# A change to a kernel

A Trainium2 kernel in raw Bass. Each change is traced through the code before it is run; then its result is given, and at the end why.

## The inputs

From the reference program:

~~~python
kernel_name = 'mk_hybrid_d2_jaxref_r8_632e92'
~~~

The reference program's inputs, by name, type and shape:

~~~text
L0_attn_a_X: float32 [2, 1024, 256]
L0_attn_a_Wq: float32 [256, 512]
L0_attn_a_Wk: float32 [256, 256]
L0_attn_a_Wv: float32 [256, 256]
L0_attn_a_Wo: float32 [512, 256]
L0_attn_b_Wq: float32 [256, 256]
L0_attn_b_Wk: float32 [256, 64]
L0_attn_b_Wv: float32 [256, 64]
L0_attn_b_Wproj: float32 [256, 256]
L0_ffn_W1: float32 [512, 256]
L0_ffn_b1: float32 [512]
L0_ffn_W2: float32 [512, 512]
L0_ffn_b2: float32 [512]
L0_ffn_W3: float32 [256, 512]
L0_ffn_b3: float32 [256]
L1_attn_a_Wq: float32 [256, 512]
L1_attn_a_Wk: float32 [256, 128]
L1_attn_a_Wv: float32 [256, 64]
L1_attn_a_Wo: float32 [256, 256]
L1_attn_a_lq1: float32 [16, 16]
L1_attn_a_lq2: float32 [16, 16]
L1_attn_a_lk1: float32 [16, 16]
L1_attn_a_lk2: float32 [16, 16]
L1_attn_a_rms_w: float32 [16]
L1_attn_b_Wq: float32 [256, 256]
L1_attn_b_Wk: float32 [256, 256]
L1_attn_b_Wv: float32 [256, 256]
L1_attn_b_Wo: float32 [256, 256]
L1_attn_b_Wbeta: float32 [256, 16]
L1_attn_b_ln_w: float32 [16, 16]
L1_attn_b_ln_b: float32 [16, 16]
L1_attn_b_Wg1: float32 [256, 16]
L1_attn_b_Wg2: float32 [16, 256]
L1_attn_b_norm_w: float32 [256]
L1_ffn_gate_W_packed: int32 [2048, 128]
L1_ffn_gate_scales: float32 [2048, 8]
L1_ffn_up_W_packed: int32 [2048, 128]
L1_ffn_up_scales: float32 [2048, 8]
L1_ffn_down_W_packed: int32 [256, 1024]
L1_ffn_down_scales: float32 [256, 64]
~~~

## The kernel

This version passes the check below. Parts that the changes do not touch are left out, as marked.

~~~python
from contextlib import ExitStack
import concourse.bass as bass
import numpy as np
from concourse import mybir
F32 = mybir.dt.float32
BF16 = mybir.dt.bfloat16
I32 = mybir.dt.int32
ALU = mybir.AluOpType
ACT = mybir.ActivationFunctionType
AX = mybir.AxisListType
ds = bass.ds
P = 128
B, T, C = 2, 1024, 256
TOK = B * T
TILES = TOK // P
BT = T // P
KC = C // P
QB = 512
# ... lines 19 to 32 left out
def load_and_constants(nc, m, x_d):
    ph = Phase(nc, "init")
    x_loaded, filled, made = ph.sem("x_loaded"), ph.sem("filled"), ph.sem("made")
    with nc.Block() as block:
# ... lines 37 to 41 left out
        def _(pool):
            pool.memset(m.ident[:], 0.0).then_inc(filled, 1)
            pool.memset(m.later_k[:], 0.0).then_inc(filled, 1)
# ... lines 45 to 47 left out
            pool.affine_select(out=m.ident[:], in_=m.ident[:], compare_op=ALU.not_equal, fill=1.0, base=0,
                               pattern=[[-1, P]], channel_multiplier=1).then_inc(made, 1)
            pool.affine_select(out=m.later_k[:], in_=m.later_k[:], compare_op=ALU.is_ge, fill=NEG, base=0,
# ... lines 51 to 56 left out
        def _(dve):
            dve.wait_ge(made, 1)
            dve.tensor_copy(m.ident_b[:], m.ident[:]).then_inc(made, 1)
    ph.close()
def norm_transpose(nc, m, tag, interleave=False):
# ... lines 62 to 67 left out
    inverse, normed, turned, copied = ph.sem("inverse"), ph.sem("normed"), ph.sem("turned"), ph.sem("copied")
    with nc.Block() as block:
        @block.vector
        def _(dve):
# ... lines 72 to 77 left out
            dve.tensor_scalar(rstd[:], mv[:, :, 1], 1e-5, None, ALU.add).then_inc(var_eps, 1)
            dve.wait_ge(root, 1)
            dve.reciprocal(rstd[:], rstd[:]).then_inc(inverse, 1)
            dve.wait_ge(inverse, 1)
# ... lines 82 to 95 left out
        def _(pe):
            for q in range(TILES // 4):
                pe.wait_ge(normed, 4 * q + 4)
                for c in range(KC):
                    for t in range(4):
                        src = xn[:, 4 * q + t, c::2] if interleave else xn[:, 4 * q + t, c * P:(c + 1) * P]
                        last = pe.transpose(m.ps[:, 2 * q + c, t * P:(t + 1) * P], src, m.ident[:])
                    last.then_inc(turned, 1)
    ph.close()
def project_rope(nc, m, tag, w_d, tiles, wv_d, kv, hd, vpad, cos_d, sin_d, scr, v_sb):
# ... lines 106 to 121 left out
    with nc.Block() as block:
        @block.sync
        def _(sp):
# ... lines 125 to 132 left out
            for par in range(2):
                sp.wait_ge(stored[par], 16 * (len(items) // 2))
# ... lines 135 to 167 left out
        def _(pool):
            for n in range(len(items)):
# ... lines 170 to 173 left out
                pool.tensor_tensor(r[:, a, :], tc[:, a, :], ts[:, a, :], ALU.add).then_inc(summed, 1)
# ... lines 175 to 196 left out
HG = 4
GB = 16 // HG
def pipelined(e, ops, per, iters, lead=8):
    def slot(i, s, end):
        for lag, fn in ops:
            if 0 <= s - lag < end:
                fn(i, s - lag)
    assert max(lag for lag, _ in ops) < lead <= per
    for s in range(lead):
        slot(0, s, per)
    with e.Fori(0, iters - 1) as i:
        for s in range(lead, per + lead):
            slot(i, s, per + lead)
    for s in range(lead, per + max(lag for lag, _ in ops)):
        slot(iters - 1, s, per)
def wait(e, sem, i, each, k):
    if isinstance(i, int):
        if i * each + k > 0:
            e.wait_ge(sem, i * each + k)
    else:
        assert k > 0
        e.wait_ge(sem, i * each + k)
def attention(nc, m, tag, scr, v_sb, wo_d, hd, kv_in_group, q_rows, scale, softcap):
    ph = Phase(nc, tag)
    plain = not softcap
# ... lines 222 to 224 left out
    aug = 3 if plain else 0
    ER = 3
    wo = ph.sb("wo", [P, GB, C])
    q_st = ph.sb("q_st", [rows + aug, 2, HG, stacks, T], BF16)
    k_st = ph.sb("k_st", [rows + aug, 2, kv_in_group, stacks, T], BF16)
    v_st = ph.sb("v_st", [P, 2, BT, kv_in_group, 32])
    e = ph.sb("e", [P, ER, HG, QB])
    rz = ph.sb("rz", [P, QB])
    y = ph.sb("y", [P, QB])
    if plain:
        q_row = ph.sb("q_row", [rows, 2, HG, T], BF16)
        k_row = ph.sb("k_row", [rows, 2, T], BF16)
        y_raw = ph.sb("y_raw", [P, QB])
        nm = ph.sb("nm", [P, HG, BT])
        nm_two = ph.sb("nm_two", [P, HG, 2, 4])
        nmT = ph.sb("nmT", [HG * BT, P])
        nmp = ph.sb("nmp", [HG * BT, 3, P], BF16)
        spread = ph.sb("spread", [P, P])
    else:
        ones = ph.sb("ones", [P, 32])
    wo_loaded, ones_set = ph.sem("wo_loaded"), ph.sem("ones_set")
    staged, row_staged = [ph.sem("staged0"), ph.sem("staged1")], [ph.sem("row_staged0"), ph.sem("row_staged1")]
    s_ready = [ph.sem("s_ready0"), ph.sem("s_ready1")]
    s_read = [ph.sem("s_read0"), ph.sem("s_read1")]
    exped, masked, weighed = ph.sem("exped"), ph.sem("masked"), ph.sem("weighed")
    raw_copied, z_spread = ph.sem("raw_copied"), ph.sem("z_spread")
    inverse, y_scaled, o_ready, o_added = ph.sem("inverse"), ph.sem("y_scaled"), ph.sem("o_ready"), ph.sem("o_added")
    row_scores, row_max, max_turned = ph.sem("row_scores"), ph.sem("row_max"), ph.sem("max_turned")
    max_step, max_staged = ph.sem("max_step"), ph.sem("max_staged")
    steps = [(qb, kt) for qb in range(T // QB) for kt in range((qb + 1) * QB // P)]
    NS, NQ = len(steps), T // QB
    PER, ITERS = 2 * NS, B * GB // 2
    ends = {s: qb for s, (qb, kt) in enumerate(steps) if kt == (qb + 1) * QB // P - 1}
    share = HG // kv_in_group
    N_DMA, SPLIT = 13, 6
    PIECES = 12
    lo_of = lambda qb, kt: max(kt * P - qb * QB, 0)
    def place(u):
        g, s = u // NS, u % NS
        return g, g % 2, s, *steps[s], lo_of(*steps[s])
    def piece(n):
        h, r = n // PIECES, n % PIECES
        if r < 4:
            return h, r, 0, (r + 1) * P, None
        t, c = 4 + (r - 4) // 2, (r - 4) % 2
        return h, t, c * QB, QB if c == 0 else (t - 3) * P, c
    with nc.Block() as block:
        @block.sync
        def _(sp):
            sp.dma_start(wo[:], wo_d.rearrange("(j p) n -> p j n", p=P)).then_inc(wo_loaded, 16)
            def stage(g):
                b, j, par = g // GB, g % GB, g % 2
                tok = slice(b * T, (b + 1) * T)
                for n in range(6):
                    row, st = (n % per) * hd, n // per
                    sp.dma_start(q_st[row:row + hd, par, :, st, :],
                                 scr[Q_PARTS[n], j * HG * hd:(j + 1) * HG * hd, tok]
                                 .rearrange("(h d) t -> d h t", d=hd)).then_inc(staged[par], 16)
                    k0 = q_rows + j * kv_in_group * hd
                    sp.dma_start(k_st[row:row + hd, par, :, st, :],
                                 scr[K_PARTS[n], k0:k0 + kv_in_group * hd, tok]
                                 .rearrange("(h d) t -> d h t", d=hd)).then_inc(staged[par], 16)
                sp.dma_start(v_st[:, par, :, :, :], v_sb[:, b * BT:(b + 1) * BT,
                                                         j * kv_in_group:(j + 1) * kv_in_group, :]).then_inc(staged[par], 16)
            def stage_rows(g):
                b, j, par = g // GB, g % GB, g % 2
                tok = slice(b * T, (b + 1) * T)
                for n in range(6):
                    sp.dma_start(q_row[n * hd:(n + 1) * hd, par, :, :],
                                 scr[Q_PARTS[n], j * HG * hd:(j + 1) * HG * hd, tok]
                                 .rearrange("(h d) t -> d h t", d=hd)).then_inc(row_staged[par], 16)
                    k0 = q_rows + j * hd
                    sp.dma_start(k_row[n * hd:(n + 1) * hd, par, :],
                                 scr[K_PARTS[n], k0:k0 + hd, tok]).then_inc(row_staged[par], 16)
            if plain:
                stage_rows(0)
                stage_rows(1)
            for g in range(B * GB):
                if g >= 2:
                    sp.wait_ge(weighed, (g - 1) * NS)
                stage(g)
                if plain:
                    sp.wait_ge(max_step, SPLIT * (g + 1))
                    for s in range(3):
                        sp.dma_start(q_st[rows + s:rows + s + 1, g % 2, :, 0, :], nmp[:, s, :]).then_inc(max_staged, 16)
                    if g + 2 < B * GB:
                        stage_rows(g + 2)
        @block.tensor
        def _(pe):
            pe.wait_ge(ones_set, 3 if plain else 1)
            pe.wait_ge(wo_loaded, 16)
            def row_piece(k):
                def run(i, u):
                    g, par, s, *_ = place(u)
                    n = 4 * s + k
# ... lines 320 to 330 stand in the diff
            def turn_maxima(i, u):
# ... lines 332 to 339 stand in the diff
                    if s == 0 and p == 0:
                        pe.wait_ge(staged[par], i * (16 * N_DMA) + (g // 2 + 1) * 16 * N_DMA)
                        if plain:
                            pe.wait_ge(max_staged, i * 96 + (g + 1) * 48)
                    wait(pe, s_read[p], i, PER, u)
                    for h in (2 * p, 2 * p + 1):
                        for st in range(stacks):
                            last = pe.matmul(m.ps[:, h, lo:QB], k_st[:, par, h // share, st, kt * P:(kt + 1) * P],
                                             q_st[:, par, h, st, qb * QB + lo:(qb + 1) * QB],
                                             start=(st == 0), stop=(st == stacks - 1))
                        if plain and kt * P >= qb * QB:
                            last = pe.matmul(m.ps[:, h, lo:lo + P], m.ident_b[:], m.later_q[:],
                                             start=False, stop=True, skip_group_check=True)
                    last.then_inc(s_ready[p], 1)
                return run
            def weigh(i, u):
                g, par, s, qb, kt, lo = place(u)
                wait(pe, exped, i, PER, u + 1)
                if kt * P >= qb * QB and not plain:
                    wait(pe, masked, i, 2 * BT, g * BT + kt + 1)
                if kt == 0:
                    wait(pe, raw_copied if plain else y_scaled, i, 2 * NQ, g * NQ + qb)
                for h in range(HG):
                    last = pe.matmul(m.ps[32 * h:32 * h + 32, 4, lo:QB], v_st[:, par, kt, h // share, :],
                                     e[:, u % ER, h, lo:QB], start=(kt == 0), stop=(s in ends))
                if not plain:
                    for h in range(HG):
                        last = pe.matmul(m.ps[32 * h:32 * h + 32, 5, lo:QB], ones[:], e[:, u % ER, h, lo:QB],
                                         start=(kt == 0), stop=(s in ends))
                last.then_inc(weighed, 1)
            def spread_z(i, u):
# ... lines 371 to 380 stand in the diff
                    if s not in ends:
                        return
                    bank = 7 if plain else 6 + half
                    wait(pe, y_scaled, i, 2 * NQ, g * NQ + qb + 1)
                    wait(pe, o_added, i, 4 * NQ, 2 * (g * NQ + qb) + half - (0 if plain else 1))
                    j = (i % 2) * 2 + g if isinstance(i, int) else (i + g // 2) % 2 * 2 + par
                    w = wo[:, j % GB, :] if isinstance(i, int) else wo[:, ds(j, 1), :].rearrange("p o c -> p (o c)")
                    for t in range(2):
                        q = (2 * half + t) * P
                        last = pe.matmul(m.ps[:, bank, t * C:(t + 1) * C], y[:, q:q + P], w, start=True, stop=True)
                    last.then_inc(o_ready, 1)
                return run
            if plain:
                pipelined(pe, [(1, turn_maxima), (0, row_piece(0)), (15, scores(0)), (0, row_piece(1)), (15, scores(1)), (0, row_piece(2)),
                               (17, weigh), (0, row_piece(3)), (18, spread_z),
                               (19, project(0)), (20, project(1))], PER, ITERS, lead=23)
            else:
                pipelined(pe, [(0, scores(0)), (0, scores(1)), (2, weigh), (3, project(0)), (4, project(1))], PER, ITERS)
        @block.scalar
        def _(act):
            def from_scores(i, u):
                g, par, s, qb, kt, lo = place(u)
                wait(act, weighed, i, PER, u - ER + 1)
                for p in range(2):
                    wait(act, s_ready[p], i, PER, u + 1)
                    src, dst = m.ps[:, 2 * p:2 * p + 2, lo:QB], e[:, u % ER, 2 * p:2 * p + 2, lo:QB]
                    if softcap:
                        act.activation(dst, src, ACT.Tanh, scale=scale / softcap).then_inc(s_read[p], 1)
                    else:
                        act.activation(dst, src, ACT.Exp, scale=scale).then_inc(s_read[p], 1)
            def exponential(i, u):
                g, par, s, qb, kt, lo = place(u)
                wait(act, s_read[1], i, PER, u + 1)
                tile = e[:, u % ER, :, lo:QB]
                act.activation(tile, tile, ACT.Exp, scale=softcap).then_inc(exped, 1)
            def signal(i, u):
                wait(act, s_read[1], i, PER, u + 1)
                act.sem_inc(exped, 1)
            def copy_raw(i, u):
                g, par, s, qb, *_ = place(u)
                if s in ends:
                    wait(act, weighed, i, PER, u + 1)
                    wait(act, y_scaled, i, 2 * NQ, g * NQ + qb)
                    act.copy(y_raw[:], m.ps[:, 4, :]).then_inc(raw_copied, 1)
            if plain:
                pipelined(act, [(15, from_scores), (15, signal), (17, copy_raw)], PER, ITERS, lead=23)
            else:
                pipelined(act, [(0, from_scores), (1, exponential)], PER, ITERS)
        @block.gpsimd
        def _(pool):
            if plain:
                pool.memset(k_st[rows:rows + aug, :, :, :, :], 1.0).then_inc(ones_set, 1)
                pool.wait_ge(ones_set, 1)
                pool.memset(spread[:], 0.0).then_inc(ones_set, 1)
                pool.wait_ge(ones_set, 2)
                sel = spread[:].rearrange("p (h r) -> p h r", r=32)
                pool.affine_select(out=sel, in_=sel, compare_op=ALU.not_equal, fill=1.0, base=-16,
                                   pattern=[[-32, HG], [0, 32]], channel_multiplier=1).then_inc(ones_set, 1)
            else:
                pool.memset(ones[:], 1.0).then_inc(ones_set, 1)
                def mask(i, u):
                    g, par, s, qb, kt, lo = place(u)
                    if kt * P >= qb * QB:
                        wait(pool, exped, i, PER, u + 1)
                        tile = e[:, u % ER, :, lo:lo + P]
                        pool.tensor_tensor(tile, tile, m.keep[:, None, :].to_broadcast([P, HG, P]),
                                           ALU.mult).then_inc(masked, 1)
                pipelined(pool, [(1, mask)], PER, ITERS)
        @block.vector
        def _(dve):
            def maxima(i, u):
                g, par, s, *_ = place(u)
                for k in range(4):
                    h, t, key, keys, c = piece(4 * s + k)
                    if 4 * s + k == 0:
# ... lines 456 to 462 stand in the diff
                    return
                step = lambda k: wait(dve, max_step, i, 2 * SPLIT, g * SPLIT + k)
                wait(dve, row_max, i, 4 * PER, 4 * u + 4)
# ... lines 466 to 472 stand in the diff
                dve.tensor_tensor(nmT[:], nmT[:], nmp[:, 0, :], ALU.subtract).then_inc(max_step, 1)
                step(4)
                dve.tensor_copy(nmp[:, 1, :], nmT[:]).then_inc(max_step, 1)
                step(5)
                dve.tensor_tensor(nmp[:, 2, :], nmT[:], nmp[:, 1, :], ALU.subtract).then_inc(max_step, 1)
            def normalise(i, u):
                g, par, s, qb, *_ = place(u)
                if s not in ends:
                    return
                n = g * NQ + qb
                if plain:
# ... lines 484 to 490 stand in the diff
            def add(half):
                def run(i, u):
                    g, par, s, qb, *_ = place(u)
                    if s not in ends:
                        return
                    wait(dve, o_ready, i, 4 * NQ, 2 * (g * NQ + qb) + half + 1)
                    b = (i * 2 + g) // GB if isinstance(i, int) else (i + g // 2) // 2
                    rows_x = m.x[:, ds(b * BT + (qb * 4 + 2 * half), 2), :]
                    dve.tensor_tensor(rows_x, rows_x, m.ps[:, 7 if plain else 6 + half, :]
                                      .rearrange("p (t c) -> p t c", c=C), ALU.add).then_inc(o_added, 1)
                return run
            if plain:
                pipelined(dve, [(0, maxima), (0, split_maxima), (18, normalise), (19, add(0)), (20, add(1))],
                          PER, ITERS, lead=23)
            else:
                pipelined(dve, [(2, normalise), (3, add(0)), (4, add(1))], PER, ITERS)
    ph.close()
def in_blocks(e, n, body):
    body(0)
    with e.Fori(1, n) as i:
        body(i)
def wait_from(e, sem, i, each, k=0):
    assert k >= 0
    if not isinstance(i, int) or i * each + k > 0:
        e.wait_ge(sem, i * each + k)
def relu_ffn(nc, m, tag, w1_d, b1_d, w2_d, b2_d, w3_d, b3_d):
    ph = Phase(nc, tag)
    H = 512
    HT = H // P
    w1 = ph.sb("w1", [P, KC, H])
    w2 = ph.sb("w2", [P, HT, H])
    w3 = ph.sb("w3", [P, HT, C])
    b1 = ph.sb("b1", [P, HT])
    b2 = ph.sb("b2", [P, HT])
    b3 = ph.sb("b3", [P, C])
    h1 = ph.sb("h1", [P, HT, QB])
    h2 = ph.sb("h2", [P, HT, QB])
    loaded, b3_added = ph.sem("loaded"), ph.sem("b3_added")
    p1, p2, p3 = ph.sem("p1"), ph.sem("p2"), ph.sem("p3")
    r1, r2, added = ph.sem("r1"), ph.sem("r2"), ph.sem("added")
    NB = TOK // QB
    with nc.Block() as block:
        @block.sync
        def _(sp):
            sp.dma_start(w1[:], w1_d.rearrange("(k p) n -> p k n", p=P)).then_inc(loaded, 16)
            sp.dma_start(w2[:], w2_d.rearrange("(k p) n -> p k n", p=P)).then_inc(loaded, 16)
            sp.dma_start(w3[:], w3_d.rearrange("(k p) n -> p k n", p=P)).then_inc(loaded, 16)
            sp.dma_start(b1[:], b1_d).then_inc(loaded, 16)
            sp.dma_start(b2[:], b2_d).then_inc(loaded, 16)
            sp.dma_start(b3[:], b3_d.partition_broadcast(P)).then_inc(loaded, 16)
        @block.gpsimd
        def _(pool):
            pool.wait_ge(loaded, 96)
            for t in range(TILES):
                pool.tensor_tensor(m.x[:, t, :], m.x[:, t, :], b3[:], ALU.add).then_inc(b3_added, 1)
        @block.tensor
        def _(pe):
            pe.wait_ge(loaded, 96)
            def block_of(i):
                for o in range(HT):
                    wait_from(pe, r1, i, HT)
                    for k in range(KC):
                        last = pe.matmul(m.ps[:, o, :], w1[:, k, o * P:(o + 1) * P], m.xnT[:, k, ds(i * QB, QB)],
                                         start=(k == 0), stop=(k == KC - 1))
                    last.then_inc(p1, 1)
                for o in range(HT):
                    wait_from(pe, added, i, HT)
                    for k in range(HT):
                        if o == 0:
                            wait_from(pe, r1, i, HT, k + 1)
                        last = pe.matmul(m.ps[:, 4 + o, :], w2[:, k, o * P:(o + 1) * P], h1[:, k, :],
                                         start=(k == 0), stop=(k == HT - 1))
                    last.then_inc(p2, 1)
                wait_from(pe, r2, i, HT, HT)
                for t in range(HT):
                    for k in range(HT):
                        last = pe.matmul(m.ps[:, 4 + t, 0:C], h2[:, k, t * P:(t + 1) * P], w3[:, k, :],
                                         start=(k == 0), stop=(k == HT - 1))
                    last.then_inc(p3, 1)
            in_blocks(pe, NB, block_of)
        @block.scalar
        def _(act):
            act.wait_ge(loaded, 96)
            def block_of(i):
                for o in range(HT):
                    wait_from(act, p1, i, HT, o + 1)
                    if o == 0:
                        wait_from(act, p2, i, HT)
                    act.activation(h1[:, o, :], m.ps[:, o, :], ACT.Relu, bias=b1[:, o:o + 1]).then_inc(r1, 1)
                for o in range(HT):
                    wait_from(act, p2, i, HT, o + 1)
                    if o == 0:
                        wait_from(act, p3, i, HT)
                    act.activation(h2[:, o, :], m.ps[:, 4 + o, :], ACT.Relu, bias=b2[:, o:o + 1]).then_inc(r2, 1)
            in_blocks(act, NB, block_of)
        @block.vector
        def _(dve):
            dve.wait_ge(b3_added, TILES)
            def block_of(i):
                for t in range(HT):
                    wait_from(dve, p3, i, HT, t + 1)
                    row = m.x[:, ds(i * HT + t, 1), :]
                    dve.tensor_tensor(row, row, m.ps[:, 4 + t:5 + t, 0:C], ALU.add).then_inc(added, 1)
# ... lines 594 to 596 left out
def dequantise(nc, m, a):
# ... lines 598 to 605 left out
    with nc.Block() as block:
# ... lines 607 to 618 left out
        def _(dve):
            dve.wait_ge(loaded, 16 * 27)
            n = 0
            for w in range(3):
                for odd in range(2):
                    dst = (m.wg, m.wu, m.wd)[w][:, odd, :]
# ... lines 625 to 631 left out
                    dve.scalar_tensor_tensor(val[:], code[:], 4.0, code[:], ALU.max, ALU.add).then_inc(step, 1)
                    dve.tensor_scalar(half[:], sign[:], -0.125, 0.5, ALU.mult, ALU.add).then_inc(step, 1)
                    dve.wait_ge(step, n + 4)
                    dve.scalar_tensor_tensor(val[:], code[:], 6.0, val[:], ALU.max, ALU.add).then_inc(step, 1)
                    dve.wait_ge(step, n + 5)
                    dve.scalar_tensor_tensor(val[:], code[:], 6.0, val[:], ALU.max, ALU.add).then_inc(step, 1)
                    dve.wait_ge(step, n + 6)
                    dve.scalar_tensor_tensor(val[:], val[:], -16.0, half[:], ALU.add, ALU.mult).then_inc(step, 1)
                    dve.wait_ge(step, n + 7)
                    dve.tensor_tensor(dst, val[:], scale[:, w, :], ALU.mult).then_inc(step, 1)
                    n += 8
    ph.close()
def gated_ffn(nc, m, tag):
# ... lines 645 to 650 left out
    with nc.Block() as block:
# ... lines 652 to 687 left out
        def _(dve):
            def block_of(i):
# ... lines 690 to 698 left out
                dve.tensor_tensor(x_block, x_block, m.ps[:, 4:8, 0:C], ALU.add).then_inc(added, 4)
            in_blocks(dve, NB, block_of)
    ph.close()
def diff_attention(nc, m, a, tag, scr, v_sb):
    ph = Phase(nc, tag)
    HD, U = 16, HG * BT
    PER, ITERS = 2 * U, GB
    q_st = ph.sb("q_st", [96, 2, 2 * HG, T], BF16)
    k_st = ph.sb("k_st", [96, 2, 2, T], BF16)
    v_st = ph.sb("v_st", [P, 2, BT, HD])
# ... lines 709 to 711 left out
    nm = ph.sb("nm", [P, 4, 2])
    e = ph.sb("e", [P, 4, 2, T])
    z = ph.sb("z", [P, 4, 2])
    rz = ph.sb("rz", [P, 4, 2])
# ... lines 716 to 728 left out
    def place(u):
        b, h, t = (u // U) % 2, (u // BT) % HG, u % BT
        return b, h, t, (t + 1) * P
    with nc.Block() as block:
        @block.sync
        def _(sp):
            for n, name in enumerate(("lq1", "lk1", "lq2", "lk2")):
                sp.dma_start(lv[:, n, :], a[name].partition_broadcast(P)).then_inc(lam_loaded, 16)
            for g in range(2 * GB):
# ... lines 738 to 748 left out
                sp.dma_start(v_st[:, b, :, :], v_sb[:, b * BT:(b + 1) * BT, j, :]).then_inc(staged[b], 16)
        @block.tensor
        def _(pe):
            def score(i, u):
# ... lines 753 to 757 left out
                for s in range(2):
                    for cc in range(t // 4 + 1):
# ... lines 760 to 764 left out
                        if diag:
                            last = pe.matmul(m.ps[:, bank, n - P:n], m.ident_b[:], m.later_k[:],
                                             start=False, stop=True, skip_group_check=True)
                last.then_inc(scored, 1)
            def turn(i, u):
# ... lines 770 to 772 left out
                for kb in range(t + 1):
                    bank = 4 + (t % 2 if t < 4 else kb // 4)
                    last = pe.transpose(m.ps[:, bank, (kb % 4) * P:(kb % 4 + 1) * P],
                                        pr[:, u % 2, kb * P:(kb + 1) * P], m.ident[:])
# ... lines 777 to 785 left out
            pipelined(pe, [(0, score), (2, turn), (3, value)], PER, ITERS)
        @block.scalar
        def _(act):
            act.wait_ge(lam_step, 2)
            act.activation(dots[:], dots[:], ACT.Exp).then_inc(lam_step, 1)
            def exps(i, u):
# ... lines 792 to 794 left out
                for s in range(2):
                    bank = 2 * (t % 2) + s if t < 4 else 2 * s
                    src = m.ps[:, bank, 0:L] if t < 4 else m.ps[:, bank:bank + 2, :].rearrange("p a n -> p (a n)")[:, 0:L]
                    act.activation(e[:, u % 4, s, 0:L], src, ACT.Exp, bias=nm[:, u % 4, s:s + 1],
# ... lines 799 to 812 left out
            pipelined(act, [(0, exps), (1, softmax), (2, copy)], PER, ITERS)
        @block.gpsimd
        def _(pool):
            def mask(i, u):
# ... lines 817 to 819 left out
                pool.tensor_tensor(tile, tile, m.later_k[:], ALU.add).then_inc(masked, 1)
            pipelined(pool, [(0, mask)], PER, ITERS)
        @block.vector
        def _(dve):
# ... lines 824 to 828 left out
            dve.tensor_reduce(dots[:], lv[:, 0:4:2, :].rearrange("p n (h d) -> p n h d", d=HD), AX.X,
                              ALU.add).then_inc(lam_step, 1)
# ... lines 831 to 836 left out
            def maxima(i, u):
# ... lines 838 to 843 left out
                dve.tensor_reduce(nm[:, u % 4, :], src, AX.X, ALU.max, negate=True).then_inc(maxed, 1)
            def mix(i, u):
                b, h, t, L = place(u)
                hh = i * HG + (h + HG * (u // PER))
# ... lines 848 to 850 left out
                dve.reciprocal(rz[:, k, :], z[:, k, :]).then_inc(inv, 1)
                wait(dve, inv, i, PER, u + 2)
                dve.scalar_tensor_tensor(c[:, k:k + 1], rz[:, k, 1:2], nlam[:, ds(hh, 1)], z[:, k, 0:1],
                                         ALU.mult, ALU.mult).then_inc(coef, 1)
                dve.tensor_scalar(rz[:, k, 0:1], rz[:, k, 0:1], -1.0, None, ALU.mult).then_inc(coef, 1)
# ... lines 856 to 862 left out
                dve.tensor_tensor_reduce(t2[:, u % 2, 0:L], e[:, er, 0, 0:L], e[:, er, 1, 0:L], rz[:, k, 0:1], 3.0e38,
                                         ALU.add, ALU.min, low[:, k:k + 1]).then_inc(lowered, 1)
            def result(i, u):
# ... lines 866 to 868 left out
                dve.reciprocal(rz2[:, k:k + 1], z2[:, k:k + 1]).then_inc(inv2, 1)
                wait(dve, inv2, i, PER, u + 1)
                wait(dve, valued, i, PER, u + 1)
                hh = i * HG + (h + HG * (u // PER))
                dve.tensor_scalar(m.y_tok[:, b * BT + t, ds(hh * HD, HD)], m.ps[:, 6 + u % 2, 0:HD],
                                  rz2[:, k:k + 1], None, ALU.mult).then_inc(scaled, 1)
            pipelined(dve, [(0, maxima), (1, mix), (3, result)], PER, ITERS)
    ph.close()
def norm_project(nc, m, tag, w_d, g_d, eps, factor):
# ... lines 878 to 885 left out
    with nc.Block() as block:
# ... lines 887 to 891 left out
        def _(dve):
# ... lines 893 to 895 left out
            dve.tensor_reduce(ms[:], sq[:].rearrange("p t (h d) -> p t h d", d=16), AX.X, ALU.add).then_inc(step, 1)
            dve.wait_ge(step, 2)
            dve.tensor_scalar(ms[:], ms[:], 1.0 / 16, eps, ALU.mult, ALU.add).then_inc(step, 1)
            dve.wait_ge(root, 1)
            dve.reciprocal(ms[:], ms[:]).then_inc(step, 1)
            dve.wait_ge(step, 4)
            dve.wait_ge(loaded, 32)
            for t in range(TILES):
# ... lines 904 to 907 left out
                if t >= 1:
                    dve.wait_ge(product, t)
                    dve.tensor_tensor(m.x[:, t - 1, :], m.x[:, t - 1, :], m.ps[:, 2 + (t - 1) % 2, 0:C],
                                      ALU.add).then_inc(added, 1)
            dve.wait_ge(product, TILES)
            dve.tensor_tensor(m.x[:, TILES - 1, :], m.x[:, TILES - 1, :], m.ps[:, 2 + (TILES - 1) % 2, 0:C], ALU.add)
# ... lines 914 to 923 left out
        def _(pe):
            pe.wait_ge(loaded, 32)
            def turn(t):
# ... lines 927 to 929 left out
                for k in range(KC):
                    last = pe.transpose(m.ps[:, t % 2, k * P:(k + 1) * P], sq[:, t, k * P:(k + 1) * P], m.ident[:])
# ... lines 932 to 944 left out
CH = 16
# ... lines 946 to 948 left out
def ttt_project(nc, m, a, tag):
# ... lines 950 to 965 left out
    with nc.Block() as block:
# ... lines 967 to 980 left out
        def _(pe):
# ... lines 982 to 1001 left out
            for src in (m.q_tok, k_flat):
                for c in range(KC):
                    for q in range(4):
# ... lines 1005 to 1009 left out
                        for t in range(4):
                            last = pe.transpose(m.ps[:, n % 8, t * P:(t + 1) * P],
                                                src[:, 4 * q + t, c * P:(c + 1) * P], m.ident[:])
# ... lines 1013 to 1015 left out
        def _(act):
# ... lines 1017 to 1030 left out
            for n in range(16):
                act.wait_ge(turned, n + 1)
                c, q = (n // 4) % 2, n % 4
                dst = (qT if n < 8 else kT)[:, c, q * QB:(q + 1) * QB]
                act.copy(dst, m.ps[:, n % 8, :]).then_inc(copied, 1)
        @block.vector
        def _(dve):
            for t in range(TILES):
# ... lines 1039 to 1046 left out
                dve.tensor_reduce(kn[:, t, :], sq[:].rearrange("p (h d) -> p h d", d=CH), AX.X, ALU.add).then_inc(norm, 1)
            dve.wait_ge(norm, TILES)
            dve.tensor_scalar(kn[:], kn[:], 1e-6, None, ALU.add).then_inc(norm, 1)
            dve.wait_ge(root, 1)
            dve.reciprocal(kn[:], kn[:]).then_inc(norm, 1)
# ... lines 1052 to 1059 left out
            for t in range(TILES):
                dve.tensor_tensor(v[:, t, :], k_flat[:, t, :], v[:, t, :], ALU.subtract).then_inc(read_d, 1)
                dve.wait_ge(read_d, TILES + 2 * t + 1)
                dve.tensor_tensor(v[:, t, :], v[:, t, :], lw[:, 1, :], ALU.add).then_inc(read_d, 1)
# ... lines 1064 to 1066 left out
def ttt_scan(nc, m, a, tag):
# ... lines 1068 to 1091 left out
    LINKS, PER = 15, 8
    bc = lambda x: x[:, :, None].to_broadcast([P, NG, CH])
    with nc.Block() as block:
# ... lines 1095 to 1117 left out
        def _(pool):
# ... lines 1119 to 1130 left out
            def spread(i, n):
                wait(pool, qh_ready, i, PER, n - 1)
                for src, dst in ((kT, kT_bd), (qT, qT_bd)):
                    for b in range(B):
                        cols = src[:, :, ds(i * (PER * CH) + (b * T + n * CH), CH)][:, :, None, :].to_broadcast([P, 2, HL, CH])
                        pool.tensor_tensor(dst[:, n % 2, 2 * b:2 * b + 2, :].rearrange("p g (h c) -> p g h c", c=CH), cols,
                                           block_mask[:].rearrange("p (h c) -> p h c", c=CH)[:, None, :, :]
                                           .to_broadcast([P, 2, HL, CH]), ALU.mult).then_inc(bd_p, 1)
            pipelined(pool, [(0, spread)], PER, NCH // PER, lead=4)
        @block.tensor
        def _(pe):
# ... lines 1142 to 1170 left out
            pipelined(pe, [(1, state), (0, early), (1, update)], PER, NCH // PER, lead=4)
        @block.scalar
        def _(act):
# ... lines 1174 to 1180 left out
            pipelined(act, [(0, square_root), (1, copy)], PER, NCH // PER, lead=4)
        @block.vector
        def _(dve):
# ... lines 1184 to 1192 left out
            def variance(i, n):
                kh = m.ps[:, 0, 0:NG * CH].rearrange("p (g e) -> p g e", e=CH)
                wait(dve, kh_ready, i, PER, n + 1)
                dve.tensor_reduce(mu[:], kh, AX.X, ALU.add).then_inc(chain, 1)
                done(i, n, 1)
                dve.scalar_tensor_tensor(cen[:], bc(mu), -1.0 / CH, kh, ALU.mult, ALU.add).then_inc(chain, 1)
# ... lines 1199 to 1201 left out
                dve.tensor_reduce(var[:], sq[:], AX.X, ALU.add).then_inc(chain, 1)
                done(i, n, 4)
                dve.tensor_scalar(var[:], var[:], 1.0 / CH, 1e-6, ALU.mult, ALU.add).then_inc(var_ready, 1)
            def spread_k(i, n):
                wait(dve, ds_ready, i, PER, n - 1)
                keys = kc[:, ds(i * PER + n, 1), :, 0:CH].rearrange("p o g d -> p (o g) d")[:, :, None, :]
                dve.tensor_tensor(k_bd[:, n % 2, :, :].rearrange("p g (h d) -> p g h d", d=CH),
                                  keys.to_broadcast([P, NG, HL, CH]),
                                  block_mask[:].rearrange("p (h d) -> p h d", d=CH)[:, None, :, :]
                                  .to_broadcast([P, NG, HL, CH]), ALU.mult).then_inc(k_spread, 1)
            def gradient(i, n):
                wait(dve, rooted, i, PER, n + 1)
                dve.reciprocal(rstd[:], root[:]).then_inc(chain, 1)
# ... lines 1215 to 1223 left out
                dve.tensor_tensor(gw[:], gw[:], tb[:, ds(i * PER + n, 1), :, :].rearrange("p o g e -> p (o g) e"),
                                  ALU.add).then_inc(chain, 1)
                done(i, n, 9)
                dve.tensor_tensor(pg[:], gw[:], hat[:], ALU.mult).then_inc(chain, 1)
                dve.tensor_reduce(m1[:], gw[:], AX.X, ALU.add).then_inc(chain, 1)
                done(i, n, 10)
                dve.tensor_reduce(m2[:], pg[:], AX.X, ALU.add).then_inc(chain, 1)
# ... lines 1231 to 1233 left out
                dve.tensor_tensor(hm[:], hm[:], bc(m1), ALU.add).then_inc(chain, 1)
                done(i, n, 14)
                dve.scalar_tensor_tensor(vv[:], hm[:], -1.0 / CH, gw[:], ALU.mult, ALU.add).then_inc(chain, 1)
# ... lines 1237 to 1244 left out
            def advance(i, n):
                wait(dve, ds_ready, i, PER, n + 1)
                dve.tensor_tensor(S[:], S[:], m.ps[:, 1, 0:NG * CH].rearrange("p (g e) -> p g e", e=CH),
                                  ALU.add).then_inc(s_ready, 1)
            pipelined(dve, [(1, variance), (0, spread_k), (1, gradient), (0, mask), (1, advance)],
                      PER, NCH // PER, lead=4)
    ph.close()
def ttt_output(nc, m, a, tag):
# ... lines 1253 to 1261 left out
    with nc.Block() as block:
# ... lines 1263 to 1272 left out
        def _(dve):
# ... lines 1274 to 1279 left out
            then(dve.tensor_reduce(mu[:], heads(z), AX.X, ALU.add))
# ... lines 1281 to 1283 left out
            then(dve.tensor_reduce(var[:], heads(sq), AX.X, ALU.add))
            then(dve.tensor_scalar(var[:], var[:], 1.0 / CH, 1e-6, ALU.mult, ALU.add))
            dve.wait_ge(root, 1)
            then(dve.reciprocal(var[:], var[:]))
            then(dve.tensor_tensor(heads(z), heads(z), wide(var), ALU.mult))
            then(dve.tensor_tensor(z[:], z[:], lw[:, 0:1, :].to_broadcast([P, TILES, C]), ALU.mult))
            then(dve.tensor_tensor(z[:], z[:], lw[:, 1:2, :].to_broadcast([P, TILES, C]), ALU.add))
            then(dve.tensor_tensor(z[:], z[:], m.q_tok[:], ALU.add))
# ... lines 1292 to 1304 left out
def build_program(nc, a, out_d, limit=99):
    m = Memory()
    with ExitStack() as ctx:
# ... lines 1308 to 1311 left out
        m.ident = sb("ident", [P, P])
        m.ident_b = sb("ident_b", [P, P], BF16)
        m.later_k = sb("later_k", [P, P], BF16)
# ... lines 1315 to 1319 left out
        m.ps = ctx.enter_context(nc.psum_tensor("ps", [P, 8, 512], F32))
# ... lines 1321 to 1429 left out
~~~

## The check

Each version is built for the chip and then run in the instruction-level simulator with its race detector on. The run must end, and the outputs must be finite and agree with the reference within bounds. A version can fail by a data race, a semaphore race, a deadlock, NaN or inf, wrong values, a read of memory that it has not written, or a refusal by the build. The simulator fills memory that was never written with NaN and refuses most reads of bytes that still belong to an earlier tile.

## Change 1, to the kernel above

~~~diff
--- before.py
+++ after.py
@@ -320,11 +320,11 @@
                     h, t, key, keys, c = piece(n)
                     if n == 0:
                         pe.wait_ge(row_staged[par], i * (12 * 16) + (g // 2 + 1) * 12 * 16)
-                    wait(pe, row_max, i, 4 * PER, 4 * u + k)
-                    last = pe.matmul(m.ps[:, 6, 0:keys], q_row[:, par, h, t * P:(t + 1) * P],
+                    wait(pe, row_max, i, 4 * PER, 4 * u + k - 1)
+                    last = pe.matmul(m.ps[:, 5 + k % 2, 0:keys], q_row[:, par, h, t * P:(t + 1) * P],
                                      k_row[:, par, key:key + keys], start=True, stop=True)
                     if c != 0:
-                        last = pe.matmul(m.ps[:, 6, keys - P:keys], m.ident_b[:], m.later_k[:],
+                        last = pe.matmul(m.ps[:, 5 + k % 2, keys - P:keys], m.ident_b[:], m.later_k[:],
                                          start=False, stop=True, skip_group_check=True)
                     last.then_inc(row_scores, 1)
                 return run
@@ -332,8 +332,8 @@
                 g, par, s, *_ = place(u)
                 if s == NS - 1:
                     wait(pe, max_step, i, 2 * SPLIT, g * SPLIT + 1)
-                    wait(pe, y_scaled, i, 2 * NQ, (g - 1) * NQ + 1)
-                    pe.transpose(m.ps[0:HG * BT, 5, 0:P], nm[:].rearrange("p h t -> p (h t)"), m.ident[:]).then_inc(max_turned, 1)
+                    wait(pe, o_added, i, 4 * NQ, 2 * (g - 1) * NQ + 2)
+                    pe.transpose(m.ps[0:HG * BT, 7, 0:P], nm[:].rearrange("p h t -> p (h t)"), m.ident[:]).then_inc(max_turned, 1)
             def scores(p):
                 def run(i, u):
                     g, par, s, qb, kt, lo = place(u)
@@ -371,10 +371,10 @@
                 g, par, s, qb, *_ = place(u)
                 if s in ends:
                     wait(pe, raw_copied, i, 2 * NQ, g * NQ + qb + 1)
-                    wait(pe, y_scaled, i, 2 * NQ, g * NQ + qb)
+                    wait(pe, o_added, i, 4 * NQ, 2 * (g * NQ + qb))
                     if qb == 0 or g == 0 or not isinstance(i, int):
                         wait(pe, max_step, i, 2 * SPLIT, (g + qb) * SPLIT + 2)
-                    pe.matmul(m.ps[:, 5, :], spread[:], y_raw[:], start=True, stop=True).then_inc(z_spread, 1)
+                    pe.matmul(m.ps[:, 7, :], spread[:], y_raw[:], start=True, stop=True).then_inc(z_spread, 1)
             def project(half):
                 def run(i, u):
                     g, par, s, qb, *_ = place(u)
@@ -456,7 +456,7 @@
                         wait(dve, max_turned, i, 2, g)
                     wait(dve, row_scores, i, 4 * PER, 4 * u + k + 1)
                     dst = nm[:, h, t:t + 1] if c is None else nm_two[:, h, c, t - 4:t - 3]
-                    dve.tensor_reduce(dst, m.ps[:, 6, 0:keys], AX.X, ALU.max, negate=True).then_inc(row_max, 1)
+                    dve.tensor_reduce(dst, m.ps[:, 5 + k % 2, 0:keys], AX.X, ALU.max, negate=True).then_inc(row_max, 1)
             def split_maxima(i, u):
                 g, par, s, *_ = place(u)
                 if s != NS - 1:
@@ -466,7 +466,7 @@
                 dve.tensor_tensor(nm[:, :, 4:8], nm_two[:, :, 0, :], nm_two[:, :, 1, :], ALU.min).then_inc(max_step, 1)
                 wait(dve, max_staged, i, 96, g * 48)
                 wait(dve, max_turned, i, 2, g + 1)
-                dve.tensor_copy(nmT[:], m.ps[0:HG * BT, 5, 0:P]).then_inc(max_step, 1)
+                dve.tensor_copy(nmT[:], m.ps[0:HG * BT, 7, 0:P]).then_inc(max_step, 1)
                 step(2)
                 dve.tensor_copy(nmp[:, 0, :], nmT[:]).then_inc(max_step, 1)
                 step(3)
@@ -484,7 +484,7 @@
                     wait(dve, z_spread, i, 2 * NQ, n + 1)
                 else:
                     wait(dve, weighed, i, PER, u + 1)
-                dve.reciprocal(rz[:], m.ps[:, 5, :]).then_inc(inverse, 1)
+                dve.reciprocal(rz[:], m.ps[:, 7 if plain else 5, :]).then_inc(inverse, 1)
                 wait(dve, inverse, i, 2 * NQ, n + 1)
                 wait(dve, o_ready, i, 4 * NQ, 2 * n)
                 dve.tensor_tensor(y[:], y_raw[:] if plain else m.ps[:, 4, :], rz[:], ALU.mult).then_inc(y_scaled, 1)
~~~

### Trace

1. Hunks in order.
   - `row_piece`: the row-score bank goes from 6 to `5 + k % 2`. The `row_max` wait drops from `4 * u + k` to `4 * u + k - 1`.
   - `turn_maxima`: the transpose goes from bank 5 to bank 7. Its wait goes from `y_scaled` at `(g - 1) * NQ + 1` to `o_added` at `2 * (g - 1) * NQ + 2`.
   - `spread_z`: the output goes from bank 5 to bank 7. Its `y_scaled` wait becomes `o_added` at `2 * (g * NQ + qb)`.
   - `maxima`: the reduce reads `5 + k % 2`.
   - `split_maxima`: the copy into `nmT` reads bank 7.
   - `normalise`: the reciprocal reads bank 7 when plain, bank 5 otherwise.

2. Constants. `T // QB` = 2 = NQ. The steps are 4 for qb 0 and 8 for qb 1, so NS = 12, PER = 24 and ITERS = 4. `ends` is {3: 0, 11: 1}. PIECES = 12 over 4 heads gives 48 pieces, which is 4 per step. With plain, `lead=23`: slots 0 to 22 are unrolled, and the Fori body runs slots 23 to 46 for i = 0, 1, 2.

3. Does the looser `row_max` wait let PE overwrite scores that VectorE still reads? With N = 4u + k, the bank is 5 + N % 2, because 4u is even. Piece N waits for N - 1 reduces, so reduces 0 to N - 2 are done. The last piece in the same bank is N - 2.
   - N = 0 and N = 1 give -1 and 0, so no wait is emitted, and each of the two banks is used for the first time in this phase.
   - N = 2 waits for 1, which covers piece 0 in bank 5.
   - In the loop the smallest u is 23, so k stays positive for the assertion in `wait`.
   
   The reduce waits `row_scores` at N + 1 and reads the same bank. PE may write one bank while VectorE reads the other, which the Trainium skill's PSUM page allows. Each piece's first matmul has start=True, and the added causal matmul follows it in the same bank, so the bit clearing in one bank leaves the other alone. This closes.

4. Who else uses bank 5 or 6 in the plain form? `weigh` uses 4, the denominator matmul into 5 is under `if not plain`, `project` uses 7, and the scores use 0 to 3. Nothing collides. The softcap form keeps its reciprocal on bank 5, where its ones-matmul writes.

5. Users of bank 7 by PE slot, for group g and the group before it:
   - `spread_z` lag 18: qb 0 of g-1 at 12g + 9, qb 1 at 12g + 17.
   - `project` lags 19 and 20: qb 0 at 12g + 10 and 12g + 11, qb 1 at 12g + 18 and 12g + 19.
   - `turn_maxima` lag 1 for u = 12g + 11: slot 12g + 12.

6. Is `spread_z` safe over earlier projections? End number n = g * NQ + qb waits for 2n adds, which is every earlier add. Its operand comes after `raw_copied`. Over the transpose it waits `max_step` at `(g + qb) * SPLIT + 2`, which is the `nmT` copy. The only end without that wait is i = 3, g = 1, qb = 1, and no transpose follows there. `project(0)` waits `y_scaled` n + 1, which comes after the reciprocal has finished through `inverse`. `project(1)` waits `o_added` 2n + 1. The data ordering of these holds.

7. Is the transpose safe over earlier projections? The last projection before slot 12g + 12 is half 1 of group g-1, qb 0. The wait value 4(g - 1) + 2 counts both of its adds. As an ordering on the bytes the wait is complete.

8. Can that wait always be met? The count comes only from `add(0)` and `add(1)` on VectorE, one increment each. VectorE's list is `[(0, maxima), (0, split_maxima), (18, normalise), (19, add(0)), (20, add(1))]`. For group g-1, qb 0, u = 12g - 9, so:
   - `normalise` runs in slot 12g + 9,
   - `add(0)` in slot 12g + 10,
   - `add(1)` in slot 12g + 11.
   
   `split_maxima` for group g has u = 12g + 11 and lag 0, so it also runs in slot 12g + 11, and it stands ahead of `add(1)` in the list.

9. Real numbers for g = 0. PE slot 12 emits no `o_added` wait, since i is the integer 0 and k = -2. It transposes into bank 7 once `max_step` is 1, and VectorE's `split_maxima(11)` receives `max_turned` 1. `spread_z` at slot 21 needs `o_added` 0 and `max_step` 2, both met. VectorE normalises u = 3 at slot 21, and `add(0)` at slot 22 raises `o_added` to 1. The prologue ends there.

10. Fori trip i = 0, slot 23, on VectorE: `maxima(23)` reduces four pieces, whose row scores PE issues in its own slot 23. Then `split_maxima(23)`, with g = 1, merges the halves, which raises `max_step` to 7. It next reaches `wait(dve, max_turned, i, 2, g + 1)`, a wait for 2. The second increment of `max_turned` comes from PE's `turn_maxima(23)` at slot 24.

11. PE at slot 24: `max_step` at g * SPLIT + 1 = 7 is met. The next line, `wait(pe, o_added, i, 4 * NQ, 2 * (g - 1) * NQ + 2)`, asks for 2. `o_added` stands at 1. The second increment is `add(1)` for u = 3, in VectorE's slot 23, behind the blocked `split_maxima(23)`. The Trainium skill's PSUM page states that VectorE's queue is strict FIFO, so that add cannot overtake. PE waits for VectorE's add, and VectorE waits for PE's transpose.

12. Could anything else raise either semaphore? `max_turned` is raised only in `turn_maxima`, and `o_added` only in `add`. The replaced wait asked for `y_scaled` 1, which `normalise` had already produced in slot 21, two slots before the block; the new one asks for an event two slots later. No timing breaks the cycle, because it follows from program order on the two queues.

13. Operands stay legal: the transpose output is F32 PSUM in one bank, VectorE reads one PSUM operand at a time, and no space changes.

14. Weighing: up to this point the bank orderings traced show no race, unwritten read or wrong value. The cycle at g = 1 is certain on every schedule and comes in the first loop trip of the plain attention. The forecast is that the run stops with PE held on `o_added` and VectorE held on `max_turned`.

Verdict before the run: it deadlocks (chance of passing: 2 in 100).

### Result

The version deadlocked.

~~~text
DeadlockException: Deadlock detected!
simulate(): machine quiescent with 10 timeline(s) still parked — deadlock:
  Core 0: PE waits for DVE, DVE waits for PE.
  The program has branches, so an instruction said to be still to come may never run.
  Core 0: PE is stuck at I-4574 (Matmult, kernel.py:336): ab_o_added (Sem118) is 1 and must be >= 2. DVE I-6471 (TensorTensor, kernel.py:499) would add 1, but comes 11 instructions after I-6447, where DVE is stuck; 14 more instructions would add to it.
  Core 0: DVE is stuck at I-6447 (TensorCopy, kernel.py:469): ab_max_turned (Sem121) is 1 and must be >= 2. PE I-4574 (Matmult, kernel.py:336) would add 1, but PE is stuck at it; 2 more instructions would add to it.
  Core 0: ACT is stuck at I-5850 (Activation, kernel.py:410): ab_s_ready0 (Sem106) is 9 and must be >= 10. PE I-4517 (Matmult, kernel.py:351) adds 1 on each pass of its loop, and PE is stuck in that loop at I-4574; 39 more instructions would add to it.
  Core 0: SP is stuck at I-3974 (DMACopy, kernel.py:309): ab_max_step (Sem122) is 7 and must be >= 12. DVE I-6438 (TensorTensor, kernel.py:466)
~~~

## Trying a fix

Step 11, from step 8's order, found it: PE at 336 needs `ab_o_added` 2 and has 1; VectorE at 469 needs `ab_max_turned` 2 and has 1. `add(1)` must precede `split_maxima` within the slot; moving it keeps the transpose's bank 7 wait.

~~~diff
--- before.py
+++ after.py
@@ -501,5 +501,5 @@
                 return run
             if plain:
-                pipelined(dve, [(0, maxima), (0, split_maxima), (18, normalise), (19, add(0)), (20, add(1))],
+                pipelined(dve, [(0, maxima), (18, normalise), (19, add(0)), (20, add(1)), (0, split_maxima)],
                           PER, ITERS, lead=23)
             else:
~~~

In slot 12g + 11 `add(1)` now runs before `split_maxima`. It needs only `project(1)`, which PE issues in its slot 12g + 11, ahead of the transpose in slot 12g + 12. The second `o_added` therefore arrives, and `max_turned` follows. `spread_z` still waits for the `nmT` copy, and counts and lags are unchanged. The remaining risk is a fault in the shared bank 7 or the two row banks that the deadlock hid; the traced waits cover both. Chance of passing: 90 in 100.

The patched version passed the check.

The run confirms that the reordered list ends the deadlock and that the waits together order the shared bank 7 correctly in the simulator; it was not run on a chip. The patch cures the fault and keeps the whole change. It gives up merging the maxima ahead of that slot's `add(1)`. "`add(1)` must precede `split_maxima` within the slot" is too strong: `(1, split_maxima)` at the list's head would also put the add first, one slot earlier.

## Why change 1 failed

The deciding rule is program order on both queues: a wait cannot be met by work queued behind an instruction that needs the waiter. The order comes from the code, and the Trainium skill's PSUM page makes VectorE's queue strict FIFO, so a chip would hang too (not run). Before the change the transpose used bank 5 and waited for `y_scaled`, which `normalise` raises two slots ahead of the merge.

The trace in hindsight. The forecast was right, and steps 8, 10 and 11 decided it. One slip is in step 10: "It next reaches `wait(dve, max_turned, i, 2, g + 1)`". The next wait is `wait(dve, max_staged, i, 96, g * 48)`, which asks for 48; SP's three group 0 DMAs supply it once `max_step` is 6, so the outcome stands. The patched version keeps the two-bank row scores and the shared bank 7, so the simulator accepts the orderings of steps 3, 6 and 7; this settles nothing about the chip.

To carry over. When a wait is moved to a later event of another engine, find that event's slot and its place in the engine's operation list, and check that nothing queued ahead of it, in that slot or an earlier one, waits for the instruction now being held or for anything queued behind that instruction, directly or through another engine.
